# A change to a kernel

A Trainium2 kernel in raw Bass. Each change is traced through the code before it is run; then its result is given, and at the end why.

## The inputs

The reference program's inputs, by name, type and shape:

~~~text
x: float32 [1, 256, 256]
ctx_1024: float32 [1, 4096, 256]
fside_BxSxS2_0: float32 [1, 256, 4096]
mask_BxSxS2_ik1: int32 [1, 256, 4096]
mask_Bx1xS2_bf1: bool [1, 1, 4096]
L0_xattn_wq_k: float32 [256, 256]
L0_xattn_wq_b: float32 [256]
L0_xattn_wk_k: float32 [256, 256]
L0_xattn_wk_b: float32 [256]
L0_xattn_wv_k: float32 [256, 256]
L0_xattn_wv_b: float32 [256]
L0_xattn_wo_k: float32 [256, 256]
L0_xattn_wo_b: float32 [256]
L0_attn_Wq: float32 [256, 256]
L0_attn_Wk: float32 [256, 256]
L0_attn_Wv: float32 [256, 256]
L0_attn_Wo: float32 [256, 256]
L0_ffn_router_w: float32 [256, 8]
L0_ffn_router_b: float32 [8]
L0_ffn_expert_w: float32 [8, 256, 256]
L0_ffn_expert_b: float32 [8, 256]
L1_xattn_wq_kernel: float32 [256, 256]
L1_xattn_wq_bias: float32 [256]
L1_xattn_wk_kernel: float32 [256, 256]
L1_xattn_wk_bias: float32 [256]
L1_xattn_wv_kernel: float32 [256, 256]
L1_xattn_wv_bias: float32 [256]
L1_xattn_wo_kernel: float32 [256, 256]
L1_xattn_wo_bias: float32 [256]
L1_attn_g: float32 [1, 1, 256]
L1_attn_b: float32 [1, 1, 256]
L1_attn_w_qkv: float32 [256, 3072]
L1_attn_w_out: float32 [1024, 256]
L1_attn_b_out: float32 [256]
L1_ffn_Wg: float32 [8, 256]
L1_ffn_W1: float32 [8, 512, 256]
L1_ffn_W2: float32 [8, 256, 512]
L1_ffn_W3: float32 [8, 512, 256]
L2_xattn_Wk: float32 [256, 256]
L2_xattn_bk: float32 [256]
L2_xattn_Wv: float32 [256, 256]
L2_xattn_bv: float32 [256]
L2_xattn_Wq: float32 [256, 256]
L2_xattn_bq: float32 [256]
L2_xattn_Wo: float32 [256, 256]
L2_xattn_bo: float32 [256]
L2_attn_W1: float32 [256, 256]
L2_attn_b1: float32 [256]
L2_attn_W2: float32 [256, 256]
L2_attn_b2: float32 [256]
L2_attn_W3: float32 [256, 256]
L2_attn_b3: float32 [256]
L2_attn_W4: float32 [256, 256]
L2_attn_b4: float32 [256]
L2_ffn_Wg: float32 [8, 256, 256]
L2_ffn_Wu: float32 [8, 256, 256]
L2_ffn_Wd: float32 [8, 256, 256]
L2_ffn_Wr: float32 [256, 8]
L2_ffn_temperature: float32 [1]
L3_xattn_Wq: float32 [256, 256]
L3_xattn_bq: float32 [256]
L3_xattn_Wk: float32 [256, 256]
L3_xattn_bk: float32 [256]
L3_xattn_Wv: float32 [256, 256]
L3_xattn_bv: float32 [256]
L3_xattn_Wo: float32 [256, 256]
L3_xattn_bo: float32 [256]
L3_attn_gamma: float32 [256]
L3_attn_beta: float32 [256]
L3_attn_Wg: float32 [256, 256]
L3_attn_bg: float32 [256]
L3_attn_Wc: float32 [256, 256]
L3_attn_bc: float32 [256]
L3_ffn_w1: float32 [256, 1024]
L3_ffn_b1: float32 [1024]
L3_ffn_w2: float32 [1024, 256]
L3_ffn_b2: float32 [256]
~~~

## The kernel

This version passes the check below. Parts that the changes do not touch are left out, as marked.

~~~python
import math
from contextlib import ExitStack
import concourse.bass as bass
from concourse import mybir
F32 = mybir.dt.float32
BF16 = mybir.dt.bfloat16
F16 = mybir.dt.float16
I32 = mybir.dt.int32
U32 = mybir.dt.uint32
U8 = mybir.dt.uint8
ALU = mybir.AluOpType
ACT = mybir.ActivationFunctionType
AX = mybir.AxisListType
P = 128
D = 256
NT = 256
QT = NT // P
# ... lines 18 to 20 left out
H = 16
HD = D // H
# ... lines 23 to 25 left out
GROUP = 4
NGROUP = KT // GROUP
UNROLL = 4
Q_SCALE = float(HD) ** -0.5
# ... lines 30 to 40 left out
R_MAX = 2 * HD
R_MASK = R_MAX + 3
R_LOW = R_MASK + 1
R_ALL = R_LOW + HD
HIGH, LOW = 0, 1
K_PIECES = [(half, part, half * HROWS + row) for part, row in ((HIGH, 0), (HIGH, HD), (LOW, R_LOW)) for half in range(HALVES)]
Q_PIECES = [(slice(0, 2 * HD), half * HROWS) for half in range(HALVES)] + \
           [(slice(0, HD), half * HROWS + R_LOW) for half in range(HALVES)]
# ... lines 49 to 63 left out
def key_tile(i):
    g, j = i // GROUP, i % GROUP
    return HKEYS // P * (j // 2) + 2 * GROUP_AT.index(g) + j % 2
def chunk_keys(j):
    n = NCHUNK // HALVES
# ... lines 69 to 75 stand in the diff
        ctx.callback(self.clear)
    def clear(self):
        for sem in self.made.values():
            self.nc.sync.sem_clear(sem)
            self.nc.release_semaphore(sem)
# ... lines 81 to 105 left out
        self.S = S
# ... lines 107 to 144 left out
def norm_dve(c, dve, S, src, dst, n=0):
# ... lines 146 to 156 left out
def norm_pool(c, pool, S, n=0):
    pool.wait_ge(S("norm_var"), n + 1)
    pool.tensor_tensor(c.rstd[:, :], c.var[:, :], c.minus_half[:, :], ALU.pow).then_inc(S("norm_rstd"), 1)
def turn_pe(c, pe, S, src, bank, name):
    for ct in range(CT):
        for t in range(QT):
            ins = pe.transpose(c.ps[:, bank, ct * NT + t * P:ct * NT + (t + 1) * P],
                               src[:, t, ct * P:(ct + 1) * P], c.ident[:, :])
    ins.then_inc(S(name), 1)
def keep_warm(c, pe, n, bank=7):
    for _ in range(n):
        pe.matmul(c.ps[:, bank, :], c.identb[:, :], c.idle[:, :], start=True, stop=True)
# ... lines 169 to 176 left out
def add_stream_dve(c, dve, S, bank):
    dve.tensor_tensor(c.x[:, :, :], c.ps[:, bank, :].rearrange("p (t d) -> p t d", t=QT), c.x[:, :, :],
                      ALU.add).then_inc(S("x_added"), 1)
    dve.wait_ge(S("x_added"), 1)
class Operands:
    def __init__(self, c, ctx):
        self.c = c
        self.kop = ctx.enter_context(c.nc.sbuf_tensor("kop", [P, UNROLL, HKEYS], F16))
        self.vraw = ctx.enter_context(c.nc.sbuf_tensor("vraw", [P, UNROLL, KT * HD], F32))
        self.S = Sems(c.nc, ctx, "ops")
    def load_piece(self, eng, l, h, piece):
        u = h % UNROLL
        if piece < len(K_PIECES):
            half, part, at = K_PIECES[piece]
            eng.dma_start(self.kop[at:at + HD, u, :],
                          self.c.kparts[l, part, HD * h:HD * (h + 1), half * HKEYS:(half + 1) * HKEYS])\
# ... lines 193 to 207 left out
class QueryParts:
# ... lines 209 to 239 left out
    def high_of(self, act, S, whole):
        for mt in range(CT):
            act.wait_ge(S("q_whole"), mt + 1)
            act.activation(self.half(self.qp[:, HIGH, :], mt), self.half(whole, mt), ACT.Copy).then_inc(S("q_part0"), 1)
# ... lines 244 to 258 left out
def project_context(c):
# ... lines 260 to 266 left out
    AHEAD = 3
# ... lines 268 to 270 left out
    SUM_AT = 6 * GROUP
# ... lines 272 to 281 left out
    with ExitStack() as ctx:
        S = Sems(nc, ctx, "kv")
        sb = lambda name, shape, dt: ctx.enter_context(nc.sbuf_tensor(name, shape, dt))
        vst = sb("vst", [P, VSLOTS, H, VB, HD], F32)
# ... lines 286 to 334 left out
        kept = c.att[:, :, :]
        @block.sync
        def _(sp):
# ... lines 338 to 357 left out
            for l in range(LAYERS):
                for n in range(NK):
# ... lines 360 to 382 left out
                    if l == 2 and n == FIND_AT + 11:
                        sp.wait_ge(S("blind_stored"), 16 * QT)
                        sp.dma_start(blind, c.blind_row.rearrange("n o -> o n").to_broadcast((P, NT))).then_inc(S("blind_loaded"), 16)
# ... lines 386 to 396 left out
        def _(pe):
# ... lines 398 to 435 left out
            for k in range(KT):
                if k == SUM_AT:
# ... lines 438 to 459 left out
        def _(act):
# ... lines 461 to 474 left out
            def weight_high(name, l):
                act.activation(w_parts[name][:, l, HIGH, :, :], w32[name][:, l, :, :], ACT.Copy,
                               scale=w_scale[name][:, l:l + 1]).then_inc(S(f"{name}_high"), 1)
            def context_high(j):
                act.activation(ctxp[:, HIGH, :, chunk_cols(j)], ctx32[:, :, chunk_cols(j)], ACT.Copy,
# ... lines 480 to 488 left out
            act.dma_start(bv[:, :, :].rearrange("p l n -> p (l n)"),
                          c.a["bv4"].rearrange("(o l) n -> o (l n)", o=1).to_broadcast((P, LAYERS * D))).then_inc(S("bv_loaded"), 16)
# ... lines 491 to 505 left out
            for j in range(2 * AHEAD):
                context_high(j)
            act.wait_ge(S("bk_scaled"), 1)
            for u, (l, n) in enumerate(units):
                if u == EARLY:
                    act.wait_ge(S("x_turned"), 1)
                    act.activation(c.xT[:, :, :], c.ps[:, X_BANK, :].rearrange("p (t n) -> p t n", t=CT), ACT.Copy)\
# ... lines 513 to 518 left out
                if u < NCHUNK - 2 * AHEAD:
                    context_high(2 * AHEAD + u)
# ... lines 521 to 528 left out
        def _(dve):
# ... lines 530 to 568 left out
            def set_scales():
# ... lines 570 to 583 left out
                by_layer = lambda a: a[:, :].unsqueeze(2).to_broadcast((P, LAYERS, CT))
# ... lines 585 to 596 left out
            stage_values(0, 0, SUM_AT)
            find_bounds()
            stage_values(0, SUM_AT, 2)
            set_scales()
            stage_values(0, SUM_AT + 2, KT - SUM_AT - 2)
# ... lines 602 to 605 left out
            for j in range(AHEAD):
# ... lines 607 to 619 left out
            def mask_factors(n):
# ... lines 621 to 627 left out
                if n % 2 == 0:
                    if i > 0:
                        dve.wait_ge(S("g_masked"), i)
                    dve.scalar_tensor_tensor(out=kept, in0=c.neg_k[:, two, :], scalar=0.0,
                                             in1=blind.unsqueeze(1).to_broadcast((P, 2, NT)), op0=ALU.is_equal, op1=ALU.add)\
# ... lines 633 to 636 left out
            for l in range(LAYERS):
                for n in range(NK):
# ... lines 639 to 648 left out
                    if l == 0 and n % 2 == 1 and AHEAD + n // 2 < NCHUNK:
                        context_low(AHEAD + n // 2)
# ... lines 651 to 657 left out
        def _(pool):
# ... lines 659 to 676 left out
            pool.tensor_tensor(root[:, :], base[:, :], exponents[:, :], ALU.pow).then_inc(S("root"), 1)
# ... lines 678 to 682 left out
            for n in range(LAYERS * PIECES):
# ... lines 684 to 694 left out
                if n == CLEAR_AT:
# ... lines 696 to 700 left out
                    pool.tensor_tensor(c.qop[:, :, :], c.qop[:, :, :], sighted[:, :].unsqueeze(1).to_broadcast((P, H, NT)), ALU.mult)\
                        .then_inc(S("sighted"), 1)
def fill_constants(c, pool, S):
# ... lines 704 to 713 left out
    pool.memset(c.den16[:, HD:HD + 1], 1.0).then_inc(S("later_placed"), 1)
# ... lines 715 to 720 left out
def queries(c, l, ctx):
    S = Sems(c.nc, ctx, f"q{l}")
    sb = lambda name, shape, dt: ctx.enter_context(c.nc.sbuf_tensor(f"{name}_q{l}", shape, dt))
# ... lines 724 to 730 left out
    stage = Stage(S)
    stage.blind = blind
    @stage.vector
# ... lines 734 to 744 left out
    @stage.gpsimd
# ... lines 746 to 749 left out
    @stage.tensor
# ... lines 751 to 761 left out
    @stage.scalar
    def _(act):
        act.activation(warm[:, :], c.ones[:, 0:1], ACT.Exp).then_inc(S("table"), 1)
        act.wait_ge(S("x_turned"), 1)
        act.activation(c.xT[:, :, :], c.ps[:, 0, :].rearrange("p (t n) -> p t n", t=CT), ACT.Copy)\
# ... lines 767 to 772 left out
    @stage.sync
    def _(sp):
# ... lines 775 to 777 left out
        if l == KEYED:
            sp.wait_ge(S("unit_row_set"), 1)
            for half in range(HALVES):
                at = half * HROWS + R_MASK
                sp.dma_start(c.qop[at:at + 1, :, :], unit_row[:, :].unsqueeze(1).to_broadcast((1, H, NT)))\
                  .then_inc(S("mask_placed"), 16)
        q.store(sp, S)
        q.load_half(sp, S, 0)
        q.load_rest(sp, S)
    return stage
def attend(c, l, by_query, weighted, ctx, asked, load_next):
    nc = c.nc
# ... lines 790 to 802 stand in the diff
    vop = sb("vop", [P, 2, KT, 32], F32)
    prob = sb("prob", [P, NP, GROUP * NT], F32)
    used = sb("used", [P, NP, GROUP * NT], F32) if weighted else prob
    best = sb("best", [P, 2, SC], F32)
    nmax = sb("nmax", [P, 2, QT], F32)
    mrest = sb("mrest", [P, 2, 2, QT], F32)
# ... lines 809 to 814 stand in the diff
        part = sb("part", [P, 4, QT, NGROUP // 2], F32)
        scale = sb("scale", [P, 4, QT, NGROUP // 2], F32)
        product = sb("product", [P, QT, NGROUP // 2], F32)
        pairs = sb("pairs", [P, QT, NGROUP // 4], F32)
        others = sb("others", [P, 2, QT], F32)
        den = sb("den", [P, 2, QT], F32)
    warm = sb("warm", [P, 1], F32)
    stage = Stage(S)
    pair = lambda b: c.ps[:, b:b + 2, :].rearrange("p b n -> p (b n)")
    first_banks = [pair(0), pair(3), pair(5)]
    last_first = [max(n for n in range(FIRST) if n % 3 == r) for r in range(3)]
    st_order = sorted((1, 2), key=lambda r: last_first[r])
# ... lines 827 to 832 stand in the diff
    @stage.sync
    def _(sp):
        sp.dma_start(c.bo[:, :], c.a["bo4"][l:l + 1, :].to_broadcast((P, D))).then_inc(S("bias"), 16)
        sp.dma_start(c.wo[:, :, :], c.a["wo4"][l, :, :].rearrange("(t p) n -> p t n", p=P)).then_inc(S("wo"), 16)
        if l + 1 < LAYERS:
# ... lines 838 to 850 left out
    @stage.tensor
    def _(pe):
# ... lines 853 to 856 left out
        def ring_bank():
            i = slots.next()
            if i >= RING:
                pe.wait_ge(S("s_read"), i - RING + 1)
            elif i < 2:
                pe.wait_ge(S("first_read"), last_first[0] + 1)
            return c.ps[:, i % RING, :]
# ... lines 864 to 870 left out
        def by_keys(h, g):
# ... lines 872 to 874 left out
            elif (n - 2) % NGROUP in SHIELD:
# ... lines 876 to 880 left out
            for j in (0, 2, 1, 3):
                half, at = divmod(key_tile(g * GROUP + j) * P, HKEYS)
                rows = half_rows(half)
                added = by_query and g not in SHIELD and g not in own
# ... lines 885 to 898 left out
        def values(n):
# ... lines 900 to 902 left out
            elif weighted:
                pe.wait_ge(S("weighted"), len(own) * h + own.index(g) + 1)
            elif g in SHIELD:
# ... lines 906 to 908 left out
            for j in range(GROUP):
                ins = pe.matmul(sums_out[32 * j:32 * j + 32, :], vop[:, h % 2, g * GROUP + j, :],
                                used[:, n % NP, j * NT:(j + 1) * NT], start=(g == 0 and not weighted),
                                stop=(g == NGROUP - 1), skip_group_check=True)
            ins.then_inc(S("pv_psum"), 1)
        def some_values(groups):
            for n in groups:
                if n % NGROUP == 0:
                    h = n // NGROUP
                    pe.wait_ge(S("v_filled"), h + 1)
                    if h + 1 < H:
# ... lines 920 to 925 stand in the diff
                values(n)
        def turn_max(h):
            pe.wait_ge(S("max_split"), h + 1)
            if h > 1:
                pe.wait_ge(S("sums_read"), h - 1)
            for t in range(QT):
                ins = pe.matmul(turn_out[:, t * P:(t + 1) * P], mpart[:, h % 2, t, :], c.identh[:, :],
# ... lines 933 to 944 stand in the diff
            pe.wait_ge(asked.S("mask_placed"), 16 * HALVES)
        for n in range(FIRST):
            if 2 * n % SC == 0:
                loaded(2 * n // SC)
# ... lines 949 to 955 left out
        for h in range(H):
            at, g, n = SC * h + AHEAD, 0, NGROUP * h - LAG
            for step in ORDER:
                if step == "C":
                    if at < SC * H:
                        if at % SC == 0:
                            loaded(at // SC)
                        by_queries(ring_bank(), at).then_inc(S("s_psum"), 1)
                    at += 1
                elif step == "K":
                    by_keys(h, g)
                    g += 1
                elif step in "Vv":
                    many = 2 if step == "V" else 1
# ... lines 970 to 972 left out
                elif step == "T" and h + 1 < H:
                    turn_max(h + 1)
                elif step == "F" and h > 0:
                    fold(h - 1)
        for n in range(NGROUP * H - LAG, NGROUP * H, 2):
            some_values((n, n + 1))
# ... lines 979 to 984 stand in the diff
            act.wait_ge(S("max_turned"), h + 1)
            for half in range(HALVES):
                rows = slice(half * HROWS + R_MAX, half * HROWS + R_MASK)
                act.activation(qop[rows, h, :], turn_out[rows, :], ACT.Copy).then_inc(S("max_set"), 1)
# ... lines 989 to 994 stand in the diff
            if h >= 4 and t == 0 and j == own[0]:
                act.wait_ge(S("gathered"), h - 3)
            act.activation(lowered, lowered, ACT.Exp, scale=-1.0, bias=best[:, h % 2, at:at + 1],
                           accum_out=part[:, h % 4, t, own.index(j):own.index(j) + 1]).then_inc(S("summed"), 1)
# ... lines 999 to 1004 left out
        if weighted:
# ... lines 1006 to 1015 left out
        for h in range(H):
            at, g = SC * h + AHEAD, 0
            for step in ORDER:
                if step == "C":
                    last = at - 1
                    if last in slot_of and last % NCHUNK in own:
                        act.wait_ge(S("s_read"), slot_of[last] + 1)
                        hh, chunk = last // SC, last % SC
                        sum_part(hh, chunk // NCHUNK, chunk % NCHUNK, below[:, last // 2 % 2, :], chunk)
# ... lines 1025 to 1031 stand in the diff
                n = NGROUP * h + g
                act.wait_ge(S("st_psum"), n + 1)
                if n >= NP:
                    act.wait_ge(S("pv_psum"), n - NP + 1)
                if g in SHIELD:
# ... lines 1037 to 1039 left out
                else:
                    act.activation(prob[:, n % NP, :], st_bank(n), ACT.Exp, scale=1.0 / SCORE_UNIT).then_inc(S("exp_done"), 1)
                if g == SUM_AT and h > 0:
                    read_sums(h - 1)
                if g == SUM_AT and weighted and h + 1 < H:
# ... lines 1045 to 1050 stand in the diff
    def _(dve):
        slots, weighs = Count(), Count()
        def chunk_max(out, bank, t, j, width, k, sem, lowered=None):
            if weighted:
                dve.tensor_tensor_reduce(out=dump[:, 0, 0:width] if lowered is None else lowered, in0=bank,
                                         in1=c.neg_q[:, t, j * CHUNK:j * CHUNK + width], scale=-1.0 / SCORE_UNIT, scalar=3.0e38,
                                         op0=ALU.add, op1=ALU.min, accum_out=out).then_inc(sem, 1)
            elif by_query:
                dve.tensor_tensor_reduce(out=dump[:, k % 2, 0:width], in0=bank,
                                         in1=c.neg_q[:, t, j * CHUNK:j * CHUNK + width], scale=1.0, scalar=-3.0e38,
                                         op0=ALU.add, op1=ALU.max, accum_out=out).then_inc(sem, 1)
            else:
                dve.tensor_reduce(out, bank, AX.X, ALU.max).then_inc(sem, 1)
        def row_max(h):
            if h > 1:
                dve.wait_ge(S("max_split"), h - 1)
            dve.tensor_reduce(nmax[:, h % 2, :], best[:, h % 2, :].rearrange("p (t j) -> p t j", t=QT), AX.X,
                              ALU.min if weighted else ALU.max, negate=not weighted).then_inc(S("max_found"), 1)
        def weigh(n):
# ... lines 1070 to 1073 left out
            dve.scalar_tensor_tensor(out=used[:, n % NP, :], in0=prob[:, n % NP, :], scalar=1.0,
                                     in1=c.gT[:, g * GROUP:(g + 1) * GROUP, :].rearrange("p k q -> p (k q)"),
                                     op0=ALU.min, op1=ALU.mult).then_inc(S("weighted"), 1)
        def normalise(h):
            i = slots.next()
            folded = c.ps[:, i % RING, 0:QT * 32].rearrange("p (t e) -> p t e", t=QT)
            dve.wait_ge(S("s_psum"), i + 1)
            if weighted:
# ... lines 1082 to 1089 stand in the diff
        dve.memset(best[:, :, :], 3.0e38 if weighted else -3.0e38).then_inc(S("best_set"), 1)
        dve.wait_ge(S("best_set"), 1)
        for n in range(FIRST):
            h, chunk = 2 * n // SC, 2 * n % SC
            dve.wait_ge(S("first_psum"), n + 1)
            if by_query and n >= 2:
                dve.wait_ge(S("first_read"), n - 1)
            if weighted and n >= NP:
                dve.wait_ge(S("summed"), n - NP + 1)
            chunk_max(best[:, h, chunk:chunk + 1], first_banks[n % 3], chunk // NCHUNK, chunk % NCHUNK, 2 * CHUNK, n,
                      S("first_read"), used[:, n % NP, :] if weighted else None)
# ... lines 1101 to 1104 left out
        for h in range(H):
            at = SC * h + AHEAD
            for step in ORDER:
                if step == "C":
                    if at < SC * H:
                        k = slots.next()
                        chunk = at % SC
                        dve.wait_ge(S("s_psum"), k + 1)
                        if by_query and k >= 2:
                            dve.wait_ge(S("s_read"), k - 1)
                        lowered = None
                        if weighted and chunk == 0:
                            dve.wait_ge(S("scaled"), QT * (at // SC - 1))
                        if chunk % NCHUNK in own:
                            lowered = below[:, at // 2 % 2, :]
                            if at >= AHEAD + 4:
# ... lines 1121 to 1123 left out
                        if chunk == SC - 1:
                            dve.wait_ge(S("s_read"), k + 1)
                            row_max(at // SC)
                    at += 1
                elif step == "W":
# ... lines 1129 to 1135 stand in the diff
        normalise(H - 1)
    @stage.gpsimd
    def _(pool):
        step = Chain(pool, S("max_step"))
        def split(h):
# ... lines 1141 to 1144 left out
            wide = lambda a: a.unsqueeze(2).to_broadcast((P, QT, HALVES))
            found, rest = mrest[:, 0, h % 2, :], mrest[:, 1, h % 2, :]
            part = lambda i: both[:, :, :, R_MAX + i]
            step(pool.tensor_scalar(found, nmax[:, h % 2, :], (SCORE_UNIT if weighted else 1.0) / MAX_UNIT, None, ALU.mult))
            step(pool.tensor_copy(part(0), wide(found)))
            step(pool.tensor_tensor(rest, found, part(0)[:, :, 0], ALU.subtract))
            step(pool.tensor_copy(part(1), wide(rest)))
            pool.tensor_tensor(part(2), wide(rest), part(1), ALU.subtract).then_inc(S("max_split"), 1)
        def fill(h):
# ... lines 1154 to 1157 left out
            pool.tensor_copy(vop[:, h % 2, :, 0:HD], vraw[:, u, :].rearrange("p (k e) -> p k e", e=HD))\
                .then_inc(S("v_filled"), 1)
        def weigh(h, g):
            n = NGROUP * h + g
            pool.wait_ge(S("exp_done"), n + 1)
            if n > 0:
                pool.wait_ge(S("weighted"), n // 2)
            if n >= NP:
                pool.wait_ge(S("pv_psum"), n - NP + 1)
# ... lines 1167 to 1172 stand in the diff
            if h > 1:
                pool.wait_ge(S("den_added"), h - 1)
            gather_step(pool.tensor_tensor(product[:, :, :], part[:, h % 4, :, :], scale[:, h % 4, :, :], ALU.mult))
            gather_step(pool.tensor_tensor(pairs[:, :, :], product[:, :, 0:2], product[:, :, 2:4], ALU.add))
            pool.tensor_tensor(others[:, h % 2, :], pairs[:, :, 0], pairs[:, :, 1], ALU.add).then_inc(S("gathered"), 1)
        seen = lambda g: c.neg_k[:, g * GROUP:(g + 1) * GROUP, :]
        def find_seen(i, g):
            pool.tensor_scalar(seen(g), seen(g), 0.0, None, ALU.is_equal).then_inc(S("seen_found"), 1)
            pool.wait_ge(S("seen_found"), 2 * i + 1)
            pool.tensor_tensor(seen(g), seen(g), asked.blind[:, :].unsqueeze(1).to_broadcast((P, GROUP, NT)), ALU.add)\
# ... lines 1183 to 1188 left out
            pool.tensor_tensor(prob[:, n % NP, :], prob[:, n % NP, :], seen(g).rearrange("p k q -> p (k q)"), ALU.mult)\
                .then_inc(S("shielded"), 1)
        pool.memset(mpart[:, :, :, :], 0.0).then_inc(S("cleared"), 1)
        pool.memset(vop[:, :, :, HD:32], 0.0).then_inc(S("cleared"), 1)
# ... lines 1193 to 1198 stand in the diff
            for i, g in enumerate(SHIELD):
                find_seen(i, g)
        split(0)
        fill(1)
# ... lines 1203 to 1205 left out
        pool.tensor_tensor(c.x[:, :, :], c.x[:, :, :], c.bo[:, :].unsqueeze(1).to_broadcast((P, QT, D)), ALU.add)\
# ... lines 1207 to 1212 left out
        for h in range(H):
# ... lines 1214 to 1219 left out
            for i, g in enumerate(SHARED):
                weigh(h, g)
                if i == 0 and 0 < h < H - 1:
                    fill(h + 1)
                if i == 1:
# ... lines 1225 to 1230 stand in the diff
def project_out(c, l, ctx, attended):
    S = Sems(c.nc, ctx, f"o{l}")
    stage = Stage(S)
# ... lines 1234 to 1239 stand in the diff
        by_tokens_pe(c, pe, [c.ps[:, 1, t * D:(t + 1) * D] for t in range(QT)], c.xT, c.wo[:, :, :],
                     None).then_inc(S("out_psum"), 1)
    @stage.scalar
    def _(act):
        act.wait_ge(S("att_turned"), 1)
        act.activation(c.xT[:, :, :], c.ps[:, 0, :].rearrange("p (t n) -> p t n", t=CT), ACT.Copy)\
           .then_inc(S("attT_ready"), 1)
    @stage.vector
    def _(dve):
        dve.wait_ge(S("out_psum"), 1)
        dve.wait_ge(attended.S("bias_added"), 1)
        add_stream_dve(c, dve, S, 1)
    return stage
def turn_act(c, act, S, bank=0, n=0):
    act.wait_ge(S("turned"), n + 1)
    act.activation(c.xT[:, :, :], c.ps[:, bank, :].rearrange("p (t n) -> p t n", t=CT), ACT.Copy)\
       .then_inc(S("xT_ready"), 1)
def halves(c, bank):
    return [c.ps[:, bank, t * D:(t + 1) * D] for t in range(QT)]
# ... lines 1259 to 1262 left out
        ins = pe.matmul(out, w(ct), srcT[:, ct, :], start=(ct == 0 and bias is None), stop=(ct == n_ct - 1))
# ... lines 1264 to 1269 left out
        self.S = Sems(c.nc, ctx, "taylor_w")
        sb = lambda name, shape: ctx.enter_context(c.nc.sbuf_tensor(f"t_{name}", shape, F32))
# ... lines 1272 to 1278 left out
def taylor(c, weights):
    nc = c.nc
    G = H // 4
    with ExitStack() as ctx:
        S = Sems(nc, ctx, "taylor")
        sb = lambda name, shape, dt: ctx.enter_context(nc.sbuf_tensor(f"t_{name}", shape, dt))
# ... lines 1285 to 1297 left out
        def _(pool):
            norm_pool(c, pool, S)
            pool.memset(vop[:, :, :, HD:32], 0.0).then_inc(S("vop_zero"), 1)
            pool.wait_ge(S("vop_zero"), 1)
            pool.memset(vop[:, :, :, HD:HD + 1], 1.0).then_inc(S("vop_ones"), 1)
        @block.tensor
        def _(pe):
# ... lines 1305 to 1310 left out
            for w, bank, name in ((wq, 1, "q_psum"), (wk, 3, "k_psum")):
                for m in range(G):
                    ins = by_channels_pe(c, pe, c.ps[:, bank + m // 2, (m % 2) * NT:(m % 2 + 1) * NT],
# ... lines 1314 to 1318 left out
            def scores(g):
                for j in range(4):
# ... lines 1321 to 1323 left out
                    rows = slice(32 * j, 32 * j + HD)
                    pe.matmul(c.ps[:, 1 + j, 0:NT], kT[rows, g, 0:P], qT[rows, g, :], start=True, stop=True)
                    pe.matmul(c.ps[:, 1 + j, NT:NT + P], kT[rows, g, P:NT], qT[rows, g, P:NT],
                              start=True, stop=True).then_inc(S("s_psum"), 1)
            def values(g):
                if g >= 2:
                    pe.wait_ge(S("acc_read"), g - 1)
                for j in range(4):
                    n = 4 * g + j
                    pe.wait_ge(S("weighted"), n + 1)
# ... lines 1334 to 1355 left out
            turn_pe(c, pe, S, c.att, 0, "turned")
            pe.wait_ge(S("xT_ready"), 2)
            by_tokens_pe(c, pe, halves(c, 1), c.xT, wo, None).then_inc(S("out_psum"), 1)
        def sums(act, g):
# ... lines 1360 to 1362 left out
            act.activation(acc[:, g % 2, :], c.ps[:, 6 + g % 2, 0:NT], ACT.Copy).then_inc(S("acc_read"), 1)
        @block.scalar
        def _(act):
# ... lines 1366 to 1369 left out
            act.activation(vop[:, :, :, 0:HD].rearrange("p t h e -> p (t h) e"),
                           c.ps[:, 5, :].rearrange("p (n e) -> p n e", e=HD), ACT.Copy).then_inc(S("v_ready"), 1)
            for g in range(G):
                for j in range(4):
                    n = 4 * g + j
                    act.wait_ge(S("s_psum"), n + 1)
                    if n >= 4:
                        act.wait_ge(S("weighted"), n - 3)
# ... lines 1378 to 1384 left out
        def _(dve):
# ... lines 1386 to 1389 left out
            def normalise(g):
                dve.wait_ge(S("turned_back"), g + 1)
                folded = c.ps[:, 5, 0:QT * P].rearrange("p (t j e) -> p t j e", t=QT, j=4)
                link(dve.tensor_scalar(den[:, :, :], folded[:, :, :, HD], 1e-12, None, ALU.add))
                link(dve.reciprocal(den[:, :, :], den[:, :, :]))
                dve.tensor_tensor(c.att[:, :, 64 * g:64 * g + 64].rearrange("p t (j e) -> p t j e", j=4),
                                  folded[:, :, :, 0:HD], den[:, :, :].unsqueeze(3).to_broadcast((P, QT, 4, HD)),
                                  ALU.mult).then_inc(S("normalised"), 1)
            for g in range(G):
                for j in range(4):
# ... lines 1400 to 1403 left out
                    dve.scalar_tensor_tensor(out=weight[:, n % 8, :], in0=square[:, j, :], scalar=1.0,
                                             in1=c.tri[:, :], op0=ALU.add, op1=ALU.mult).then_inc(S("weighted"), 1)
# ... lines 1406 to 1411 left out
class FirstExpertWeights:
    def __init__(self, c, ctx):
        self.c = c
        self.S = Sems(c.nc, ctx, "first_w")
        sb = lambda name, shape: ctx.enter_context(c.nc.sbuf_tensor(f"f_{name}", shape, F32))
# ... lines 1417 to 1420 left out
    def load(self, sp):
        a = self.c.a
        sp.dma_start(self.router[:, :, :], tiles(a["f_router"])).then_inc(self.S("router"), 16)
        sp.dma_start(self.router_b[:, :], a["f_router_b"].to_broadcast((P, E))).then_inc(self.S("router_b"), 16)
# ... lines 1425 to 1427 left out
def first_expert(c, weights):
    nc = c.nc
    TURN_SHARE, ADD_BIAS = 3, 5
    with ExitStack() as ctx:
        S = Sems(nc, ctx, "first")
        sb = lambda name, shape, dt: ctx.enter_context(nc.sbuf_tensor(f"f_{name}", shape, dt))
# ... lines 1434 to 1475 left out
        def _(act):
# ... lines 1477 to 1482 left out
            act.activation(shareT[:, :], c.ps[0:E, 6, 0:NT], ACT.Copy).then_inc(S("shareT_ready"), 1)
        @block.vector
        def _(dve):
            norm_dve(c, dve, S, c.x, c.xn)
            link = Chain(dve, S("step"))
            dve.wait_ge(S("logits"), 1)
            dve.wait_ge(weights.S("router_b"), 16)
            link(dve.tensor_tensor(logits[:, :, :], c.ps[:, 1, 0:QT * E].rearrange("p (t e) -> p t e", t=QT),
                                   weights.router_b[:, :].unsqueeze(1).to_broadcast((P, QT, E)), ALU.add))
# ... lines 1492 to 1515 left out
def norm_twice_dve(c, dve, S):
# ... lines 1517 to 1525 left out
    for t in range(QT):
        dve.tensor_scalar(c.att[:, t, :], c.x[:, t, :], c.moments[:, t, 0:1], c.rstd[:, t:t + 1],
                          ALU.subtract, ALU.mult).then_inc(S("norm_done"), 1)
def turn_scaled_act(c, act, S, scales, gb, bank=0):
    act.wait_ge(S("turned"), 1)
    act.wait_ge(scales, 16)
    for ct in range(CT):
        act.activation(c.xT[:, ct, :], c.ps[:, bank, ct * NT:(ct + 1) * NT], ACT.Identity, scale=gb[:, 0, ct:ct + 1],
                       bias=gb[:, 1, ct:ct + 1]).then_inc(S("xT_ready"), 1)
def add_bias_pool(c, pool, S, bias):
    pool.wait_ge(S("bias_loaded"), 16)
    pool.wait_ge(S("norm_done"), QT)
    pool.tensor_tensor(c.x[:, :, :], c.x[:, :, :], bias[:, :].unsqueeze(1).to_broadcast((P, QT, D)), ALU.add)\
# ... lines 1539 to 1543 left out
        self.S = Sems(c.nc, ctx, "frames_w")
# ... lines 1545 to 1555 left out
def frames(c, weights, load_next):
# ... lines 1557 to 1561 left out
    with ExitStack() as ctx:
        S = Sems(nc, ctx, "frames")
        sb = lambda name, shape, dt: ctx.enter_context(nc.sbuf_tensor(f"m_{name}", shape, dt))
# ... lines 1565 to 1575 left out
        rden = sb("rden", [P, 4, QT], F32)
# ... lines 1577 to 1587 left out
        def _(sp):
            sp.dma_start(bo[:, :], c.a["m_bo"].to_broadcast((P, D))).then_inc(S("bias_loaded"), 16)
# ... lines 1590 to 1593 left out
            for half in range(HALVES):
                at = half * HROWS + R_MASK
                sp.dma_start(c.ops.kop[at:at + 1, :, :], neg_row[0:1, half * HKEYS:(half + 1) * HKEYS].unsqueeze(1)
                             .to_broadcast((1, UNROLL, HKEYS))).then_inc(S("mask_placed"), 16)
            sp.wait_ge(S("mask_placed"), 16 * HALVES)
        @block.gpsimd
        def _(pool):
# ... lines 1601 to 1610 left out
            for m in range(M):
                pool.wait_ge(S("inverted"), m + 1)
                if m >= 2:
                    pool.wait_ge(S("p_turned"), 2 * (m - 1))
                for h in heads(m):
                    for t in range(QT):
                        pool.tensor_scalar(pn[:, h % 4, cols[t]], p[:, h % 4, cols[t]], rden[:, h % 4, t:t + 1], 1.0,
                                           ALU.mult, ALU.mult).then_inc(S("p_scaled"), 1)
        @block.tensor
        def _(pe):
            keep_warm(c, pe, NORM_FILL)
            pe.wait_ge(S("norm_done"), QT)
            turn_pe(c, pe, S, c.att, 0, "turned")
# ... lines 1624 to 1634 left out
            def scores(m):
                if m >= 2:
                    pe.wait_ge(S("s_read"), 4 * (m - 1))
                for t, keys in ((0, slice(0, P)), (1, slice(0, NT))):
                    for h in heads(m):
# ... lines 1640 to 1642 left out
                        if t == 1:
                            ins.then_inc(S("s_psum"), 1)
# ... lines 1645 to 1695 left out
        def _(act):
            turn_scaled_act(c, act, S, weights.S("scales"), gb)
            def take_projected(n):
                act.wait_ge(S("qk_psum"), n + 1)
                k, m = n // (M // 2), 2 * (n % (M // 2))
                act.activation((qT, kT)[k][:, m:m + 2, :], c.ps[:, 1 + n % 4, :].rearrange("p (m n) -> p m n", n=NT),
                               ACT.Copy, scale=(DH ** -0.5, 1.0)[k]).then_inc(S("qk_read"), 1)
# ... lines 1703 to 1710 left out
            def take_turned(m):
# ... lines 1712 to 1715 left out
                act.activation(pT[:, h % 4, :], c.ps[:, 3, 0:3 * P], ACT.Copy).then_inc(S("pT_even"), 1)
            def take_out(m):
                act.wait_ge(S("pv_psum"), m + 1)
                act.activation(oT[:, m, :], c.ps[:, 5 + m % 2, 0:NT], ACT.Copy).then_inc(S("o_read"), 1)
# ... lines 1720 to 1729 left out
        def _(dve):
# ... lines 1731 to 1735 left out
            def tops(m):
                dve.wait_ge(S("s_psum"), 2 * (m + 1))
# ... lines 1738 to 1747 left out
            def divide(m):
                dve.wait_ge(S("exp_done"), 4 * (m + 1))
                if m >= 2:
                    dve.wait_ge(S("p_scaled"), 4 * (m - 1))
                dve.reciprocal(rden[:, two(m), :], total[:, two(m), :]).then_inc(S("inverted"), 1)
# ... lines 1753 to 1763 left out
            divide(0)
            take_value(2)
            take_value(3)
            for m in range(TURN, M + TURN):
                if m < M:
                    tops(m)
                if m - 1 < M:
                    divide(m - 1)
# ... lines 1772 to 1775 left out
def scale_norm_dve(c, dve, S, gb):
    dve.wait_ge(S("norm_done"), 2 * QT)
    dve.wait_ge(S("scales"), 32)
    for t in range(QT):
        dve.tensor_tensor(c.att[:, t, :], c.att[:, t, :], gb[:, 0, :], ALU.mult).then_inc(S("scaled"), 1)
    dve.wait_ge(S("scaled"), QT)
    for t in range(QT):
        dve.tensor_tensor(c.att[:, t, :], c.att[:, t, :], gb[:, 1, :], ALU.add).then_inc(S("scaled"), 1)
def experts_pe(c, pe, S, weights, HT):
    HB = HT // 2
    def up(e):
        pe.wait_ge(weights.S(f"up{e}"), 32)
        for b in range(HB):
# ... lines 1789 to 1791 left out
            for w, bank, name in ((weights.w1, 1, "gate_psum"), (weights.w3, 3, "up_psum")):
                for i in range(2):
                    m = 2 * b + i
                    ins = by_channels_pe(c, pe, c.ps[:, bank + n % 2, i * NT:(i + 1) * NT],
# ... lines 1796 to 1846 left out
        self.S = Sems(c.nc, ctx, "choose")
        sb = lambda name, shape, dt: ctx.enter_context(c.nc.sbuf_tensor(f"e_{name}", shape, dt))
# ... lines 1849 to 1859 left out
def experts_choose(c, weights):
    nc = c.nc
    w1, S = weights.w1, weights.S
# ... lines 1863 to 1869 left out
    with ExitStack() as ctx:
        sb = lambda name, shape, dt: ctx.enter_context(nc.sbuf_tensor(f"e_{name}", shape, dt))
# ... lines 1872 to 1881 left out
        rden = sb("rden", [E, 1], F32)
# ... lines 1883 to 1914 left out
        def _(pe):
# ... lines 1916 to 1952 left out
            for g in range(G):
                pe.wait_ge(S(f"up{g}"), 32)
                for w, bank, name in ((w1, 4, "gate_psum"), (w3, 6, "up_psum")):
                    for ct in range(CT):
                        for i in range(EG):
                            e = g * EG + i
                            ins = pe.matmul(c.ps[32 * i:32 * i + 32, bank + g, :], chosen[:, ct, e * PLACES:(e + 1) * PLACES],
# ... lines 1960 to 1982 left out
        def _(act):
# ... lines 1984 to 1987 left out
            act.activation(chosen[:, :, :], c.ps[:, 3, :].rearrange("p (t n) -> p t n", t=CT), ACT.Copy)\
               .then_inc(S("chosen_ready"), 1)
            act.wait_ge(S("shares_turned"), 1)
            act.activation(spread[:, :, :, :], c.ps[:, 0, :].rearrange("p (g t n) -> p g t n", g=G, t=QT), ACT.Copy)\
# ... lines 1992 to 1995 left out
            for g in range(G):
                act.wait_ge(S("hid_turned"), g + 1)
                act.activation(hidT[:, g, :, :], c.ps[:, 1 + g, :].rearrange("p (m n) -> p m n", m=HT), ACT.Copy)\
                   .then_inc(S("hidT_ready"), 1)
            for g in range(G):
                act.wait_ge(S("down_psum"), g + 1)
                act.activation(result[:, g, :], c.ps[:, 6 + g, 0:D], ACT.Copy).then_inc(S("result_ready"), 1)
        @block.vector
        def _(dve):
            by_place = lambda a: a.unsqueeze(3).to_broadcast((P, QT, E, PLACES))
            two = lambda bank: c.ps[:, bank, 0:QT * E].rearrange("p (t e) -> p t e", t=QT)
            norm_dve(c, dve, S, c.x, c.xn)
            link = Chain(dve, S("step"))
# ... lines 2009 to 2024 left out
            link(dve.reciprocal(rden[:, :], total[:, :]))
            dve.tensor_scalar(share_e[:, :], taken_ex[:, :], rden[:, :], None, ALU.mult).then_inc(S("share_found"), 1)
            dve.wait_ge(S("counted"), 1)
            dve.wait_ge(S("place"), 1)
            link(dve.tensor_tensor(here[:, :, :, :], by_place(two(1)),
                                   place[:, :].unsqueeze(1).unsqueeze(1).to_broadcast((P, QT, E, PLACES)), ALU.is_equal))
# ... lines 2031 to 2042 left out
class PlainWeights:
    def __init__(self, c, ctx):
        self.c = c
        self.S = Sems(c.nc, ctx, "plain_w")
        sb = lambda name, shape: ctx.enter_context(c.nc.sbuf_tensor(f"s_{name}", shape, F32))
# ... lines 2048 to 2051 left out
    def load(self, sp):
        a = self.c.a
        sp.dma_start(self.bqk[:, :, :], a["s_bqk"]).then_inc(self.S("bqk"), 16)
        sp.dma_start(self.bv[:, :], a["s_bv"].to_broadcast((P, D))).then_inc(self.S("bv"), 16)
        sp.dma_start(self.bo[:, :], a["s_bo"].to_broadcast((P, D))).then_inc(self.S("bias_loaded"), 16)
        for k in range(4):
            sp.dma_start(self.w[:, k, :, :], tiles(a["s_w"][k, :, :])).then_inc(self.S("weights"), 16)
def plain_attention(c, weights):
    nc = c.nc
    SCALE = D ** -0.5
    with ExitStack() as ctx:
        S = Sems(nc, ctx, "plain")
        sb = lambda name, shape, dt: ctx.enter_context(nc.sbuf_tensor(f"s_{name}", shape, dt))
# ... lines 2065 to 2080 left out
        def _(pool):
# ... lines 2082 to 2086 left out
            pool.tensor_tensor(c.x[:, :, :], c.x[:, :, :], weights.bo[:, :].unsqueeze(1).to_broadcast((P, QT, D)), ALU.add)\
                .then_inc(S("bias_added"), 1)
        @block.tensor
        def _(pe):
# ... lines 2091 to 2106 left out
            ins.then_inc(S("s_psum"), 1)
# ... lines 2108 to 2120 left out
        def _(act):
# ... lines 2122 to 2133 left out
            act.activation(pT[:, :, :], c.ps[:, 1, :].rearrange("p (m n) -> p m n", n=NT), ACT.Copy)\
               .then_inc(S("pT_ready"), 1)
            act.wait_ge(S("o_psum"), 1)
            act.activation(oT[:, :, :], c.ps[:, 2, :].rearrange("p (m n) -> p m n", n=NT), ACT.Copy)\
               .then_inc(S("oT_ready"), 1)
        @block.vector
        def _(dve):
# ... lines 2141 to 2147 left out
            dve.tensor_tensor(v[:, :, :], c.ps[:, 5, :].rearrange("p (t d) -> p t d", t=QT),
                              weights.bv[:, :].unsqueeze(1).to_broadcast((P, QT, D)), ALU.add).then_inc(S("v_ready"), 1)
            dve.wait_ge(S("s_psum"), 1)
# ... lines 2151 to 2153 left out
            link = Chain(dve, S("step"))
# ... lines 2155 to 2160 left out
class ZoneWeights:
# ... lines 2162 to 2164 left out
        self.S = Sems(c.nc, ctx, "zone_w")
        sb = lambda name, shape: ctx.enter_context(c.nc.sbuf_tensor(f"z_{name}", shape, F32))
# ... lines 2167 to 2171 left out
    def load(self, sp):
        sp.dma_start(self.router[:, :, :], tiles(self.c.a["z_router"])).then_inc(self.S("router"), 16)
        sp.dma_start(self.temp[:, :], self.c.a["z_temp"].to_broadcast((P, 1))).then_inc(self.S("router"), 16)
        load_experts(self.c, sp, self.S, "z", self.w1, self.w3, self.w2)
def zone_experts(c, weights):
# ... lines 2177 to 2180 left out
    with ExitStack() as ctx:
        S = Sems(nc, ctx, "zone")
        sb = lambda name, shape, dt: ctx.enter_context(nc.sbuf_tensor(f"z_{name}", shape, dt))
# ... lines 2184 to 2222 left out
        def _(dve):
# ... lines 2224 to 2226 left out
            link = Chain(dve, S("step"))
            wide = lambda a: a.unsqueeze(2).to_broadcast((P, QT, E))
# ... lines 2229 to 2261 left out
class LastWeights:
# ... lines 2263 to 2265 left out
        self.S = Sems(c.nc, ctx, "last_w")
        sb = lambda name, shape: ctx.enter_context(c.nc.sbuf_tensor(name, shape, F32))
# ... lines 2268 to 2274 left out
    def load(self, sp):
        a, S = self.c.a, self.S
# ... lines 2277 to 2281 left out
        sp.dma_start(self.b2[:, :], a["g_b2"].to_broadcast((P, D))).then_inc(S("b2"), 16)
        sp.dma_start(self.w1[:, :, :], tiles(a["g_w1"])).then_inc(S("w1"), 16)
        sp.dma_start(self.w2[:, :, :], tiles(a["g_w2"])).then_inc(S("w2"), 16)
def recurrence(c, weights):
    nc = c.nc
    with ExitStack() as ctx:
        S = Sems(nc, ctx, "gru")
        sb = lambda name, shape, dt: ctx.enter_context(nc.sbuf_tensor(f"r_{name}", shape, dt))
# ... lines 2290 to 2299 left out
        def _(pool):
            pool.wait_ge(S("norm_var"), 2)
            pool.tensor_tensor(rstd[:, :, :], var[:, :, :], c.minus_half[:, :].unsqueeze(1).to_broadcast((P, 2, QT)), ALU.pow)\
                .then_inc(S("norm_rstd"), 1)
        @block.tensor
        def _(pe):
            keep_warm(c, pe, NORM_FILL)
            pe.wait_ge(S("norm_done"), QT)
            turn_pe(c, pe, S, c.att, 0, "turned")
# ... lines 2309 to 2332 left out
        def _(dve):
# ... lines 2334 to 2343 left out
            for t in range(QT):
                dve.tensor_scalar(c.att[:, t, :], c.x[:, t, :], c.moments[:, t, 0:1], rstd[:, 1, t:t + 1],
# ... lines 2346 to 2366 left out
def feed_forward(c, weights):
    nc = c.nc
    HT = weights.HIDDEN // P
    with ExitStack() as ctx:
        S = Sems(nc, ctx, "ffn")
        sb = lambda name, shape, dt: ctx.enter_context(nc.sbuf_tensor(f"g_{name}", shape, dt))
# ... lines 2373 to 2377 left out
        def _(pool):
# ... lines 2379 to 2381 left out
            pool.tensor_tensor(c.x[:, :, :], c.x[:, :, :], weights.b2[:, :].unsqueeze(1).to_broadcast((P, QT, D)), ALU.add)\
# ... lines 2383 to 2413 left out
def program(nc, a, out, steps=None):
    ctx = ExitStack()
    with ctx:
        c = Core()
        c.nc, c.a = nc, a
        sb = lambda name, shape, dt: ctx.enter_context(nc.sbuf_tensor(name, shape, dt))
        c.ps = ctx.enter_context(nc.psum_tensor("ps", [P, 8, 512], F32))
# ... lines 2421 to 2423 left out
        c.att = sb("att", [P, QT, D], F32)
# ... lines 2425 to 2445 left out
        c.qparts = nc.dram_tensor("qparts", (PARTS * HD, H, NT), F16).ap()
# ... lines 2447 to 2487 left out
def cross(c, l, by_query, weighted, load_next=None):
    with ExitStack() as ctx:
# ... lines 2490 to 2492 left out
        attended = attend(c, l, by_query, weighted, ctx, asked, load_next)
        added = project_out(c, l, ctx, attended)
        run_in_turn(c.nc, asked or Stage(None), attended, added)
# ... lines 2496 to 2498 left out
        S = Sems(nc, ctx, "end")
# ... lines 2500 to 2516 left out
def lay_out(inputs, np):
    i = {k: np.asarray(v) for k, v in inputs.items()}
    stack = lambda names, turn=(): np.ascontiguousarray(
        np.stack([i[n].T if n in turn else i[n] for n in names]))
# ... lines 2521 to 2526 left out
    turned_heads = lambda a: np.ascontiguousarray(a.reshape(*a.shape[:-1], H, HD).swapaxes(-1, -2).reshape(a.shape))
# ... lines 2528 to 2531 left out
    out["ctxT"] = np.ascontiguousarray(i["ctx_1024"][0].T)
# ... lines 2533 to 2535 left out
    out["gT"] = np.ascontiguousarray(i["fside_BxSxS2_0"][0].T[by_tile])
    out["mask"] = np.ascontiguousarray(i["mask_BxSxS2_ik1"][0][:, by_chunk])
    out["maskT"] = np.ascontiguousarray(i["mask_BxSxS2_ik1"][0].T[by_tile])
    out["mask_keys"] = np.ascontiguousarray(i["mask_Bx1xS2_bf1"][0]).view(np.uint8)
    for w in "qk":
        spaced = np.zeros((D, H, 32), np.float32)
        spaced[:, :, :HD] = i[f"L0_attn_W{w}"].T.reshape(D, H, HD)
        out[f"t_w{w}"] = spaced.reshape(D, H * 32)
    for w in "vo":
        out[f"t_w{w}"] = np.ascontiguousarray(i[f"L0_attn_W{w}"].T)
# ... lines 2546 to 2549 left out
    by_channel = lambda a: a.reshape(CT, P).T
# ... lines 2551 to 2553 left out
    out["e_router"] = np.ascontiguousarray(i["L1_ffn_Wg"].T)
# ... lines 2555 to 2557 left out
    per_channel = lambda a: np.asarray(a).reshape(CT, P).T
# ... lines 2559 to 2563 left out
    out["r_w"] = np.stack([i["L3_attn_Wg"].T, i["L3_attn_Wc"].T])
    out["r_bias"] = np.ascontiguousarray(np.stack([per_channel(i[f"L3_attn_{n}"]) for n in ("bg", "bc")], 1))
    out["g_w1"], out["g_w2"], out["g_b2"] = i["L3_ffn_w1"], i["L3_ffn_w2"], i["L3_ffn_b2"][None]
    out["g_b1"] = np.ascontiguousarray(i["L3_ffn_b1"].reshape(-1, P).T)
# ... lines 2568 to 2571 left out
~~~

## The check

Each version is built for the chip and then run in the instruction-level simulator with its race detector on. The run must end, and the outputs must be finite and agree with the reference within bounds. A version can fail by a data race, a semaphore race, a deadlock, NaN or inf, wrong values, a read of memory that it has not written, or a refusal by the build. The simulator fills memory that was never written with NaN and refuses most reads of bytes that still belong to an earlier tile.

## Change 1, to the kernel above

~~~diff
--- before.py
+++ after.py
@@ -69,7 +69,7 @@
     return (j + j // n) % HALVES, j % n * CHUNK
 WEIGHTED_ORDER = "WK CCK C V C T C WK CCK C V F C WKK CCC V C KK W CCC V".replace(" ", "")
 MASKED_ORDER = "CCKKCCV CCKKCCCV CKKCF CTKCCV KCCV".replace(" ", "")
-PLAIN_ORDER = "CCKKCCV CKCKCCV KCKCF CCTCKKCV CCV".replace(" ", "")
+PLAIN_ORDER = "CCKKCV CKCCKCV CKCCFTKCCKCV CKCCV".replace(" ", "")
 class Sems:
     def __init__(self, nc, ctx, prefix):
         self.nc, self.prefix, self.made = nc, prefix, {}
@@ -790,13 +790,14 @@
     SC = QT * NCHUNK
     LAG = 2 if weighted else 4
     NP = 2 * LAG
-    AHEAD = 32 if weighted else 24
+    AHEAD = 32 if weighted else 24 if by_query else 26
     FIRST = AHEAD // 2
     ORDER = WEIGHTED_ORDER if weighted else MASKED_ORDER if by_query else PLAIN_ORDER
-    SUM_AT, TURN_AT = (1, 1) if weighted else (3, 4) if by_query else (3, 5)
+    SUM_AT, TURN_AT = (1, 1) if weighted else (3, 4) if by_query else (3, 4)
     SHIELD = (1, 5) if l == SHIELDED else ()
     SHARED = (0, 2, 4, 6) if weighted else ()
     RING = 3
+    aside = lambda h: not by_query and h < H - 1
     ops, kop, qop, vraw = c.ops, c.ops.kop, c.qop, c.ops.vraw
     S = Sems(nc, ctx, f"att{l}")
     sb = lambda name, shape, dt: ctx.enter_context(nc.sbuf_tensor(f"{name}_a{l}", shape, dt))
@@ -809,6 +810,8 @@
     mpart = sb("mpart", [P, 2, QT, P], F16)
     acc = sb("acc", [P, 2, NT], F32)
     rden = sb("rden", [P, 2, QT], F32)
+    folded_sums = None if by_query else sb("folded_sums", [P, 2, QT, 32], F32)
+    minus_one = None if by_query else sb("minus_one", [P, QT], F32)
     dump = sb("dump", [P, 1, CHUNK] if weighted else [P, 2, 2 * CHUNK], BF16) if by_query else None
     if weighted:
         below = sb("below", [P, 2, CHUNK], F32)
@@ -827,6 +830,7 @@
     st_bank = lambda n: first_banks[st_order[n % 2]]
     sums_out = c.ps[:, 7, 0:NT]
     turn_out = c.ps[:, 7, NT:2 * NT]
+    fold_out = c.ps[:, 7, 0:QT * 32]
     own = [g for g in range(NGROUP) if weighted and g not in SHARED]
     summed = lambda h, t, j: FIRST + SC // 2 * (h - 2) + len(own) * t + own.index(j) + 1
     shields = lambda n: len(SHIELD) * (n // NGROUP) + SHIELD.index(n % NGROUP)
@@ -920,6 +924,8 @@
                         pe.wait_ge(S("max_set"), HALVES * (h + 2))
                     if h > 0:
                         pe.wait_ge(S("sums_read"), h)
+                    if h > 0 and aside(h - 1):
+                        pe.wait_ge(S("fold_read"), h)
                 if weighted and n % NGROUP not in own:
                     sums(n)
             for n in groups:
@@ -933,12 +939,12 @@
                                 start=True, stop=True)
             ins.then_inc(S("max_turned"), 1)
         def fold(h):
-            bank = ring_bank()
+            bank = fold_out if aside(h) else ring_bank()
             pe.wait_ge(S("sums_read"), h + 1)
             for t in range(QT):
                 ins = pe.matmul(bank[:, t * 32:(t + 1) * 32], acc[:, h % 2, t * P:(t + 1) * P], c.fold[:, :],
                                 start=True, stop=True)
-            ins.then_inc(S("s_psum"), 1)
+            ins.then_inc(S("folded" if aside(h) else "s_psum"), 1)
         if asked is not None:
             pe.wait_ge(asked.S("rows_cleared"), 16 * HALVES)
         if l == KEYED:
@@ -979,6 +985,7 @@
         fold(H - 1)
         keep_warm(c, pe, FOLD_FILL, 3)
         stage.reads = slots.n
+        stage.divided = 0 if by_query else H - 1
     @stage.scalar
     def _(act):
         def place_max(h):
@@ -989,6 +996,12 @@
         def read_sums(h):
             act.wait_ge(S("pv_psum"), NGROUP * (h + 1))
             act.activation(acc[:, h % 2, :], sums_out, ACT.Copy).then_inc(S("sums_read"), 1)
+        def read_fold(h):
+            act.wait_ge(S("folded"), h + 1)
+            if h > 1:
+                act.wait_ge(S("divided"), h - 1)
+            act.activation(folded_sums[:, h % 2, :, :], fold_out.rearrange("p (t e) -> p t e", t=QT), ACT.Copy)\
+               .then_inc(S("fold_read"), 1)
         if asked is None:
             act.activation(warm[:, :], c.ones[:, 0:1], ACT.Exp).then_inc(S("table"), 1)
         def sum_part(h, t, j, lowered, at):
@@ -1025,7 +1038,7 @@
                     if at < SC * H:
                         slot_of[at] = slots.next()
                     at += 1
-                if step == "F" and h > 0:
+                if step == "F" and h > 0 and not aside(h - 1):
                     slots.next()
                 if step != "K":
                     continue
@@ -1045,6 +1058,8 @@
                     find_scale(h + 1)
                 if g == TURN_AT and h + 1 < H:
                     place_max(h + 1)
+                if g == TURN_AT and h > 0 and aside(h - 1):
+                    read_fold(h - 1)
                 g += 1
         read_sums(H - 1)
     @stage.vector
@@ -1082,8 +1097,10 @@
                 dve.wait_ge(S("gathered"), h + 1)
                 dve.tensor_tensor(den[:, h % 2, :], folded[:, :, HD], others[:, h % 2, :], ALU.add).then_inc(S("den_added"), 1)
                 dve.wait_ge(S("den_added"), h + 1)
+            if not by_query:
+                dve.wait_ge(S("divided"), H - 1)
             dve.reciprocal(rden[:, h % 2, :], den[:, h % 2, :] if weighted else folded[:, :, HD]).then_inc(S("den_inverted"), 1)
-            dve.wait_ge(S("den_inverted"), h + 1)
+            dve.wait_ge(S("den_inverted"), h + 1 if by_query else 1)
             dve.tensor_tensor(c.att[:, :, HD * h:HD * (h + 1)], folded[:, :, 0:HD],
                               rden[:, h % 2, :].unsqueeze(2).to_broadcast((P, QT, HD)), ALU.mult)\
                .then_inc(S("s_read"), 1)
@@ -1129,7 +1146,7 @@
                     k = weighs.next()
                     if k > 0:
                         weigh(NGROUP * ((k - 1) // len(own)) + own[(k - 1) % len(own)])
-                elif step == "F" and h > 0:
+                elif step == "F" and h > 0 and not aside(h - 1):
                     normalise(h - 1)
         if weighted:
             weigh(NGROUP * (H - 1) + own[-1])
@@ -1167,6 +1184,12 @@
             pool.tensor_tensor(used[:, n % NP, :], prob[:, n % NP, :],
                                c.gT[:, g * GROUP:(g + 1) * GROUP, :].rearrange("p k q -> p (k q)"), ALU.mult)\
                 .then_inc(S("weighted_pool"), 1)
+        def divide(h):
+            pool.wait_ge(S("fold_read"), h + 1)
+            pool.tensor_tensor(rden[:, h % 2, :], folded_sums[:, h % 2, :, HD], minus_one[:, :], ALU.pow).then_inc(S("inverted"), 1)
+            pool.wait_ge(S("inverted"), h + 1)
+            pool.tensor_tensor(c.att[:, :, HD * h:HD * (h + 1)], folded_sums[:, h % 2, :, 0:HD],
+                               rden[:, h % 2, :].unsqueeze(2).to_broadcast((P, QT, HD)), ALU.mult).then_inc(S("divided"), 1)
         gather_step = Chain(pool, S("gather_step"))
         def gather(h):
             pool.wait_ge(S("scaled"), QT * (h + 1))
@@ -1193,6 +1216,9 @@
         pool.wait_ge(S("cleared"), 2)
         pool.memset(vop[:, :, :, HD:HD + 1], 0.0 if weighted else 1.0).then_inc(S("cleared"), 1)
         pool.wait_ge(S("cleared"), 3)
+        if not by_query:
+            pool.memset(minus_one[:, :], -1.0).then_inc(S("cleared"), 1)
+            pool.wait_ge(S("cleared"), 4)
         fill(0)
         if l == SHIELDED:
             pool.wait_ge(asked.S("blind_found"), 1)
@@ -1225,6 +1251,8 @@
                     gather(h)
             if not SHARED and 0 < h < H - 1:
                 fill(h + 1)
+            if h > 0 and aside(h - 1):
+                divide(h - 1)
             for g in SHIELD[2:]:
                 shield(h, g)
     return stage
@@ -1234,6 +1262,8 @@
     @stage.tensor
     def _(pe):
         pe.wait_ge(attended.S("s_read"), attended.reads)
+        if attended.divided:
+            pe.wait_ge(attended.S("divided"), attended.divided)
         turn_pe(c, pe, S, c.att, 0, "att_turned")
         pe.wait_ge(S("attT_ready"), 1)
         pe.wait_ge(attended.S("wo"), 16)
~~~

### Trace

**Step 1. Hunks in order.**
- `PLAIN_ORDER` is rewritten.
- For `not by_query`, `AHEAD` goes 24→26 (`FIRST` 12→13) and `TURN_AT` 5→4. `aside(h)` is true for h 0..14 there.
- SBUF gains `folded_sums` [P,2,QT,32] F32 and `minus_one` [P,QT] F32. `fold_out` is bank 7, columns 0:64.
- PE: `some_values` also waits `fold_read`. `fold` targets bank 7 and increments `folded`. `stage.divided` is new.
- ACT: `read_fold` (waits `folded`, `divided`; increments `fold_read`), called at g=4. The slot skip becomes conditional.
- DVE: `normalise` waits `divided`, with a changed `den_inverted` wait. It is skipped for aside heads.
- Pool: `divide` (semaphores `inverted`, `divided`) and a fourth `cleared`.
- `project_out`: PE waits `divided`.

**Step 2. Order counts.** The new string is `CCKKCV | CKCCKCV | CKCCFTKCCKCV | CKCCV`. C: 3+4+6+3=16. K: 2+2+3+1=8. V: 4, each two values, so 8. The old string gives C 4+4+2+4+2=16, K 8, V 4. The totals agree, and `at` and `g` advance by 16 and 8 per head. NCHUNK and NGROUP are both 8 by these counts.

**Step 3. First phase with 13 passes.** n=0..12 covers chunks 0..25, heads 0 and 1. `last_first` becomes [12,10,11], so `st_order` stays (1,2). Ring slots 0 and 1 wait `first_read` 13, which frees banks 0 and 1 after n=12; ring bank 2 is outside pairs 0, 3 and 5. DVE produces 13 increments without depending on the ring. Chunks 24 and 25 feed `row_max(1)`: its slot wait `s_psum` follows PE's wait for `first_read` 13, so the column written at n=12 is ordered before the reduction even apart from the hidden lines 1101 to 1104.

**Step 4. Head ends.** At h=0, `at` runs 26..41. `at`=31 is the sixth C and triggers `row_max(1)`; T comes after ten Cs. At h=14, `at` starts at 250, so six real Cs reach 255 and `row_max(15)`, before T. At h=15 no C is real and T is skipped. The split needed by each T therefore has its maxima issued before it.

**Step 5. Slots.** Do three engines still agree? PE: `bank = fold_out if aside(h) else ring_bank()`. ACT: `if step == "F" and h > 0 and not aside(h - 1)`. DVE has the same condition. None takes a slot for heads 0..14. Head 15 takes one on PE and one in `normalise(H - 1)`. `attended.reads` is that total; the counts match.

**Step 6. `has_written` in bank 7.** Per the Trainium skill's PSUM page, a first matmul clears the bits of the whole bank over the quadrants written, so a fold or turn inside a `sums_out` group would destroy it. With LAG 4, n starts at 8h-4: V1 does 8h-4, 8h-3; V2 does 8h-2, 8h-1; V3 does 8h, 8h+1; V4 does 8h+2, 8h+3. F and T lie between V2 and V3, where head h-1's group is complete and head h's has not begun. The partial sums are safe.

**Step 7. Bank 7 reads against PE writes.** Columns do not separate accesses; the bank does.
- ACT `read_sums(h-1)` at g=3 waits `pv_psum` 8h (V2 done). PE's next bank 7 write is F, which waits `sums_read` h.
- T follows F on PE. Could T write while ACT reads the fold? For h=1..14 ACT runs `place_max(h + 1)` first, waiting `max_turned` h+2, which T increments. Only then does `read_fold(h - 1)` start. PE completes matmuls in order, so both writes are over.
- V3 waits `max_set`, `sums_read` h and `fold_read` h before starting. The last wait is indented outside `h + 1 < H`, so at h=15 it waits `fold_read` 15, the increment of `read_fold(14)`.
- At h=0 there is no F, and V3 waits for `max_set` 4.
All printed bank 7 pairs are ordered.

**Step 8. Deadlock between PE and ACT.** Is K before T able to trap ACT? ACT at g=4 exponentiates, then waits for T. PE has issued K4, then needs C C (DVE), F (`sums_read` from g=3), T (Pool split). None needs ACT past g=3. K5 and K6 follow T. Buffer waits: exp g needs `pv_psum` 8h+g-7; g=7 needs 8h, given by V2. In the next head g=3 needs 8h+4, given by V4, and g=4 needs 8h+5, from that head's V1, ahead of K4. These are all reachable.

**Step 9. Pool chain.** `divide(h - 1)` ends iteration h and waits `fold_read` h. `read_fold(h-1)` waits `divided` h-2, i.e. `divide(h-3)`, from Pool iteration h-2. `fill(h+1)` lies before it, and V3 of iteration h uses `fill(h)`, made earlier. The `split` call is in lines 1214 to 1219, left out; it cannot be placed exactly, but the printed lines put the divide after that region. No cycle appears: fold, then ACT read, then divide.

**Step 10. SBUF reuse.** `folded_sums[h%2]`: `read_fold(h)` waits `divided` h-1, covering `divide(h-2)`. `rden[h%2]` is rewritten by `divide(h)` only after `fold_read` h+1, which ACT gave after that same wait, so the earlier multiply has finished. `acc[h%2]`: `read_sums(h)` waits `pv_psum` 8(h+1), issued on PE after `fold(h-2)`. Every half is closed.

**Step 11. Final head on DVE.** `fold(15)` uses the ring. `normalise(15)` waits `divided` 15, so `rden[:,1]` last used by `divide(13)` is free. Only one `den_inverted` increment exists in a plain layer, and the wait is 1, not 16. That count is right.

**Step 12. New operands.** Pool reads `folded_sums`, `minus_one` and `rden`, all SBUF; GpSimd cannot touch PSUM and does not here. `minus_one` is written before any divide and confirmed by `cleared` 4, after a wait for 3, so earlier waits keep their meaning. `ALU.pow` with a tensor exponent already appears on Pool in `norm_pool`. Shapes: [P,2] for inversion; [P,2,16] times broadcast [P,2,16]. Column HD is within 32. Growth is 512+8 bytes per partition; the total cannot be formed. Four new semaphores are released with the stage.

**Step 13. `c.att` handover.** Pool writes heads 0..14, DVE head 15, in disjoint columns. Earlier transposes on PE precede its folds, ordering them through `fold_read`. `project_out` waits `s_read` for DVE and `divided` 15 for Pool. Since `attended.divided` is set in the earlier PE body, like `reads`, the value should exist.

**Step 14. Weighing.** No fault is found on the printed lines. The riskiest new access is the fold in bank 7, shared with sums and turned maxima; the `fold_read` wait in `some_values` and the `place_max`-then-`read_fold` order close it. Residual risk sits in hidden waits (loads, splits) and in space. The forecast is a pass.

Verdict before the run: it passes the check (chance of passing: 87 in 100).

### Result

The version passed the check. It also gave the right result on a Trainium2 chip.

## Why change 1 passed

A near version failed with a data race:

~~~text
PsumBankConflict: PSUM bank conflict (core 0): Activation READ(ps) and the earlier PE WRITE(ps) both use PSUM bank 7, partitions 32-63, and nothing orders them: the earlier instruction is PE instruction #5043 and engine Activation is only synchronized with PE instructions through #5036.
Prior Instruction I-14058 :  PE Matmult out=[dt.float32@ps_set+3616:[[4096, 128], [1, 32]]] in=[dt.float32@fold_set:[[32, 128], [1, 32]], dt.float32@acc_a2_set+128:[[512, 128], [1, 128]]] start_tensor_calc=True stop_tensor_calc=True tile_size=(128, 128) tile_position=(0, 0)  update:S[att2_folded]++1
[cut]
~~~

From that version to this one:

~~~diff
--- before.py
+++ after.py
@@ -70,5 +70,5 @@
 WEIGHTED_ORDER = "WK CCK C V C T C WK CCK C V F C WKK CCC V C KK W CCC V".replace(" ", "")
 MASKED_ORDER = "CCKKCCV CCKKCCCV CKKCF CTKCCV KCCV".replace(" ", "")
-PLAIN_ORDER = "KCC VCCKKCCV CKC T CK F CKCCV CCKC VCK".replace(" ", "")
+PLAIN_ORDER = "CCKKCV CKCCKCV CKCCFTKCCKCV CKCCV".replace(" ", "")
 class Sems:
     def __init__(self, nc, ctx, prefix):
@@ -791,8 +791,8 @@
     LAG = 2 if weighted else 4
     NP = 2 * LAG
-    AHEAD = 32 if weighted else 24 if by_query else 28
+    AHEAD = 32 if weighted else 24 if by_query else 26
     FIRST = AHEAD // 2
     ORDER = WEIGHTED_ORDER if weighted else MASKED_ORDER if by_query else PLAIN_ORDER
-    SUM_AT, TURN_AT = (1, 1) if weighted else (3, 4) if by_query else (2, 3)
+    SUM_AT, TURN_AT = (1, 1) if weighted else (3, 4) if by_query else (3, 4)
     SHIELD = (1, 5) if l == SHIELDED else ()
     SHARED = (0, 2, 4, 6) if weighted else ()
@@ -1098,4 +1098,6 @@
                 dve.tensor_tensor(den[:, h % 2, :], folded[:, :, HD], others[:, h % 2, :], ALU.add).then_inc(S("den_added"), 1)
                 dve.wait_ge(S("den_added"), h + 1)
+            if not by_query:
+                dve.wait_ge(S("divided"), H - 1)
             dve.reciprocal(rden[:, h % 2, :], den[:, h % 2, :] if weighted else folded[:, :, HD]).then_inc(S("den_inverted"), 1)
             dve.wait_ge(S("den_inverted"), h + 1 if by_query else 1)
~~~

The tightest place is bank 7, which holds `sums_out`, `turn_out` and `fold_out`. Different columns give no protection: the Trainium skill says two engines must stay apart by bank and 32-partition quadrant.

In the passing version `PLAIN_ORDER` has `FT`, so PE issues `fold(h - 1)` before `turn_max(h + 1)`. ACT's `place_max(h + 1)` waits `max_turned` h+2, raised by the later matmul. Matmuls complete in order, so both writes are over before ACT reads. The next bank 7 write, in the third V, waits `max_set`, `sums_read` and `fold_read`.

The near version has `T CK F`. There `max_turned` says nothing about the fold after it, and `fold` waits only `sums_read`, which `read_sums` had already given. The message names a fold matmul (`update:S[att2_folded]++1`) against an ACT read of partitions 32-63. The read is likely `place_max`: R_MAX is 32 and R_MASK 35, so its first half reads rows 32 to 34 of `turn_out`, while `read_fold` waits `folded`. The order string is the difference that closes this race. The added wait for `divided` H-1 guards `rden`, which is SBUF, not this bank.

The trace in hindsight. The forecast was right. Step 7 decided it: `place_max` waits for T, T follows F on PE, and "both writes are over". Step 6 places F and T between the second and third V, also sound. Step 9 rested on left-out lines for `split`, and steps 12 and 13 left the SBUF total and the hand-over of `attended.divided` open. The build and the simulator pass settle the space and deadlock doubts for the program; the chip run also gave the right result.

To carry over. When an order string moves PE writes that share a PSUM bank, check for each ACT read of that bank that ACT has by then waited, for this read or before an earlier one, on a semaphore raised by the last PE write issued before the next guarded one, whichever columns are used.
